# A change to a kernel

A Trainium2 kernel in raw Bass. Each change is traced through the code before it is run; then its result is given, and at the end why.

## The inputs

The reference program's inputs, by name, type and shape:

~~~text
x: float32 [16, 64, 512]
ctx_4096: float32 [16, 64, 512]
pos_BxS2: int32 [16, 64]
mask_BxSxS2_ik0: int32 [16, 64, 64]
L0_xattn_Wq: float32 [64, 64]
L0_xattn_bq: float32 [64]
L0_xattn_Wk: float32 [64, 64]
L0_xattn_bk: float32 [64]
L0_xattn_Wv: float32 [64, 64]
L0_xattn_bv: float32 [64]
L0_xattn_Wo: float32 [64, 64]
L0_xattn_bo: float32 [64]
L0_ffn_gate_w: float32 [512, 8]
L0_ffn_expert_w: float32 [8, 512, 512]
L1_ffn_gate_w: float32 [512, 8]
L1_ffn_up_w: float32 [512, 1024]
L1_ffn_down_w: float32 [1024, 512]
L1_ffn_fc1_w: float32 [512, 256]
L1_ffn_fc2_w: float32 [256, 512]
L1_ffn_expert_w: float32 [256, 256]
L1_ffn_ln_gamma: float32 [512]
L1_ffn_ln_beta: float32 [512]
L2_xattn_Wq: float32 [512, 4096]
L2_xattn_Wk: float32 [512, 1024]
L2_xattn_Wv: float32 [512, 1024]
L2_xattn_Wo: float32 [4096, 512]
L2_ffn_weight: float32 [512, 512]
L2_ffn_bias: float32 [512]
L2_ffn_centroids: float32 [64, 512]
L2_ffn_assignments: int32 [512]
L3_xattn_Wq: float32 [512, 512]
L3_xattn_bq: float32 [512]
L3_xattn_Wk: float32 [512, 512]
L3_xattn_bk: float32 [512]
L3_xattn_Wv: float32 [512, 512]
L3_xattn_bv: float32 [512]
L3_xattn_interference: float32 [16, 4, 4]
L3_xattn_amp: float32 [1]
L3_xattn_Wo: float32 [512, 512]
L3_xattn_bo: float32 [512]
L3_ffn_c1_w: float32 [16, 512]
L3_ffn_c2_w: float32 [1792, 16]
L3_ffn_w1: float32 [1792, 512]
L3_ffn_w2t: float32 [1792, 512]
~~~

## The kernel

This version passes the check below. Parts that the changes do not touch are left out, as marked.

~~~python
from contextlib import ExitStack
import numpy as np
import concourse.bass as bass
from concourse import mybir
F32 = mybir.dt.float32
F32R = mybir.dt.float32r
I32 = mybir.dt.int32
U32 = mybir.dt.uint32
ALU = mybir.AluOpType
ACT = mybir.ActivationFunctionType
AX = mybir.AxisListType.X
P = 128
B, S, D = 16, 64, 512
NT = B * S // P
# ... lines 15 to 19 left out
H0, WIN = 8, 16
HD0 = S // H0
PADL = WIN // 2
KW = D + WIN - 1
# ... lines 24 to 107 left out
X, XT, CT, C, CONST = 0, 4096, 8192, 12288, 16384
# ... lines 109 to 111 left out
R = (SMALL + 1024 + 7) // 8 * 8
# ... lines 113 to 119 left out
    def __init__(self, sem, base=0, total=None):
        self.sem, self.base, self.total = sem, base, total
# ... lines 122 to 124 left out
class Machine:
# ... lines 126 to 130 left out
        self.bank = ctx.enter_context(nc.psum_tensor("banks", [P, 8, 512], F32))
# ... lines 132 to 136 left out
    def sem(self, name, total=None):
        if self.fresh:
            self.fresh -= 1
            s = Sem(self.ctx.enter_context(self.nc.semaphore(name)), 0, total)
        else:
            old = self.spare.pop(0)
            s = Sem(old.sem, old.base + old.total, total)
        if total:
            self.spare.append(s)
        return s
    def buf(self, name, at, words, dtype=F32):
        assert at + words <= WORDS and at % 8 == 0
        return self.nc.alloc_sbuf_tensor_at(name, [P, words], dtype, offset=self.at + 4 * at)
    def use(self, name, words, split=0):
        self.words = words
        self.plain = self.buf(name, R, words)
        self.split = self.buf(name + "_split", R + words, split, F32R) if split else None
    def f(self, at, n, *shape):
        if at < R:
            t = self.A[:, at:at + n]
        elif at < R + self.words:
            t = self.plain[:, at - R:at - R + n]
        else:
            return self.r(at, n, *shape).bitcast(F32)
        return shaped(t, shape)
    def r(self, at, n, *shape):
        at -= R + self.words
        assert at >= 0
        return shaped(self.split[:, at:at + n], shape)
    def const(self, name):
        lo, hi = CONST_AT[name]
        return self.A[:, CONST + lo:CONST + hi]
    def load(self, sp, to, src, sem, part=P):
        sp.dma_start(self.f(to, src.shape[-1])[0:part, :], src).then_inc(sem.sem, 16)
    def own(self, v, ins):
        ins.then_inc(self.vector_self.sem, 1)
        self.vector_own += 1
        v.wait_ge(*self.vector_self(self.vector_own))
    def moments(self, v, norm, t):
        f = self.f
        self.own(v, v.bn_stats(f(STAT + 6 * t, 6), f(X + t * D, D)))
        ins = v.bn_aggr(f(MEAN + 2 * t, 2), f(STAT + 6 * t, 6))
        if t % 4 == 3:
            self.own(v, ins)
            var = f(MEAN + 2 * (t - 3), 8, 4, 2)[:, :, 1]
            v.tensor_scalar(f(RSTD + t - 3, 4), var, EPS, None, ALU.add).then_inc(self.var_done.sem, 1)
    def rsqrt(self, g, norm):
        if norm == 0:
            g.wait_ge(*self.half_set(1))
        for h in range(2):
            self.rsqrt_half(g, norm, h)
    def rsqrt_half(self, g, norm, h):
        f = self.f
        g.wait_ge(*self.var_done(2 * norm + h + 1))
        g.tensor_tensor(f(RSTD + 4 * h, 4), f(RSTD + 4 * h, 4), f(HALVES, 4), ALU.pow).then_inc(self.rstd_done.sem, 1)
    def scale(self, v, norm, xn):
        f = self.f
        for t in range(NT):
            if t % 4 == 0:
                v.wait_ge(*self.rstd_done(2 * norm + t // 4 + 1))
            v.tensor_scalar(f(xn + t * D, D), f(X + t * D, D), f(MEAN + 2 * t, 1), f(RSTD + t, 1), ALU.subtract,
                            ALU.mult).then_inc(self.xn_done.sem, 1)
def mm(pe, dst, lhsT, rhs, k=0, n=1):
    return pe.matmul(dst, lhsT=lhsT, rhs=rhs, start=(k == 0), stop=(k == n - 1))
def mm3(pe, dst, lhsT, rhs, k, n):
    for x, (i, j) in enumerate(((0, 0), (0, 1), (1, 0))):
        s = pe.matmul(dst, lhsT=lhsT[i], rhs=rhs[j], start=(k == 0 and x == 0), stop=(k == n - 1 and x == 2))
    return s
def turn4(m, pe, b, src):
    for c in range(DC):
        s = pe.transpose(m.bank[:, b, c * P:(c + 1) * P], src[:, c * P:(c + 1) * P], m.const("ident"))
    return s
def attn0(m):
    f, r, A, bank, dram = m.f, m.r, m.A, m.bank, m.dram
    Q0, K0, V0 = XT, R, R + NT * KW
    TOP, PROD = V0 + NT * KW, CT
    DOTS = TOP + D
    ATT = DOTS + WIN * D
    SELT = ATT + 2 * WIN * D
    AV, PAIRS, SUM = K0, 4, PROD
    m.use("window", 2 * NT * KW + (1 + WIN) * D, 2 * WIN * D + 2 * P)
    w0_in, x_in, c_in, const_in = (m.sem(n) for n in ("w0_in", "x_in", "c_in", "const_in"))
    pads_set, proj_mm, proj_out = (m.sem(n, k) for n, k in (("pads_set", 4), ("proj_mm", 24), ("proj_out", 24)))
    prod_v, prod_g, dots_mm, dots_out = (
        m.sem(n, k) for n, k in (("prod_v", 80), ("prod_g", 48), ("dots_mm", 128), ("dots_out", 16)))
    top_done, sub_v, sub_g, exp_done = (
        m.sem(n, k) for n, k in (("top_done", 1), ("sub_v", 2), ("sub_g", 2), ("exp_done", 4)))
    sum_done, att_v, att_g, hi_done = (
        m.sem(n, k) for n, k in (("sum_done", 4), ("att_v", 2), ("att_g", 2), ("att_hi", 4)))
    low_v, low_g = m.sem("att_low_v", 3), m.sem("att_low_g", 1)
    selt_done, wide_mm, av_done, pair_done, out_mm = (
        m.sem(n, k) for n, k in (("selt_done", 8), ("wide_mm", 128), ("av_done", 128), ("pair_done", 64),
                                 ("out0_mm", 64)))
    add_done = m.sem("add0_done")
    todo = [(j, t) for t in range(NT) for j in (1, 2)] + [(0, t) for t in range(NT)]
    ON_G = (1, 4, 6)
    ON_V = tuple(t for t in range(NT) if t not in ON_G)
    cuts = [slice(c * P, (c + 1) * P) for c in range(4)]
    order = (1, 0, 3, 2)
    scale0 = HD0 ** -0.5
    bias0 = f(W0 + 4 * P, 4)
    dots = f(DOTS, WIN * D, WIN, D)
    hi, lo = r(ATT, WIN * D, WIN, D), r(ATT + WIN * D, WIN * D, WIN, D)
    def over_w(at, cut):
        return f(at, D)[:, cut].unsqueeze(1).broadcast_to([P, WIN, P])
    def sync(sp):
        m.load(sp, W0, dram["w0"], w0_in)
        m.load(sp, X, dram["x"], x_in)
        m.load(sp, C, dram["c"], c_in)
        m.load(sp, CONST, dram["const"], const_in)
    def tensor(pe):
        pe.wait_ge(*w0_in(16))
        pe.wait_ge(*c_in(16))
        for n, (j, t) in enumerate(todo):
            if n >= 8:
                pe.wait_ge(*proj_out(n - 7))
            if j == 0:
                pe.wait_ge(*m.xn_done(t + 1))
            src = XT if j == 0 else C
            mm(pe, bank[:, n % 8, :], f(W0 + j * P, P), f(src + t * D, D)).then_inc(proj_mm.sem, 1)
        pe.wait_ge(*const_in(16))
        pe.wait_ge(*proj_out(24))
        at = CONST + CONST_AT["selw"][0] + P - 16
        for w in range(WIN):
            if w >= 2:
                pe.wait_ge(*dots_out(w - 1))
            for t in range(NT):
                if t in ON_G:
                    pe.wait_ge(*prod_g(w * len(ON_G) + ON_G.index(t) + 1))
                else:
                    pe.wait_ge(*prod_v(w * len(ON_V) + ON_V.index(t) + 1))
                sel = A[:, at - 16 * (t % 2):at - 16 * (t % 2) + 32]
                mm(pe, bank[t // 2 * 32:t // 2 * 32 + 32, w % 2, :], sel, f(PROD + t * D, D), t % 2,
                   2).then_inc(dots_mm.sem, 1)
        pe.wait_ge(*low_v(3))
        pe.wait_ge(*low_g(1))
        def to_out(k):
            t = k // (WIN // 2)
            pe.wait_ge(*pair_done(k + 1))
            if k % (WIN // 2) == 0 and t >= 2:
                pe.wait_ge(*add_done(t - 1))
            mm(pe, bank[:, 4 + t % 2, :], f(W0 + 3 * P, P), f(AV + 2 * (k % PAIRS) * D, D), k % (WIN // 2),
               WIN // 2).then_inc(out_mm.sem, 1)
        for n in range(NT * WIN):
# ... lines 281 to 288 stand in the diff
            s.then_inc(wide_mm.sem, 1)
            if n % 2 and n >= 5:
                to_out((n - 5) // 2)
        to_out(NT * WIN // 2 - 2)
        to_out(NT * WIN // 2 - 1)
    def vector(v):
        v.wait_ge(*x_in(16))
        for t in range(NT):
            m.moments(v, 0, t)
        m.scale(v, 0, XT)
        v.wait_ge(*proj_out(24))
        v.wait_ge(*pads_set(4))
        v.memset(f(TOP, D), -3e38)
        for w in range(WIN):
            for t in ON_V:
                if w:
                    v.wait_ge(*dots_mm(NT * (w - 1) + t + 1))
                v.tensor_tensor(f(PROD + t * D, D), f(Q0 + t * D, D), f(K0 + t * KW + w, D),
                                ALU.mult).then_inc(prod_v.sem, 1)
            if w % 2:
                for u in (w - 2, w - 1):
                    if u >= 0:
                        v.wait_ge(*dots_out(u + 1))
                        m.own(v, v.tensor_tensor(f(TOP, D), f(TOP, D), f(DOTS + u * D, D), ALU.max))
        v.wait_ge(*dots_out(WIN))
        s = v.tensor_tensor(f(TOP, D), f(TOP, D), f(DOTS + (WIN - 1) * D, D), ALU.max)
        s.then_inc(top_done.sem, 1)
        v.wait_ge(*top_done(1))
        for c in (1, 3):
            v.tensor_tensor(dots[:, :, cuts[c]], dots[:, :, cuts[c]], over_w(TOP, cuts[c]),
                            ALU.subtract).then_inc(sub_v.sem, 1)
        for c in order:
            cut = cuts[c]
            v.wait_ge(*exp_done(c + 1))
            m.own(v, v.tensor_reduce(f(SUM, D)[:, cut], dots[:, :, cut].rearrange("p w t -> p t w"), axis=AX, op=ALU.add))
            s = v.reciprocal(f(SUM, D)[:, cut], f(SUM, D)[:, cut])
            s.then_inc(sum_done.sem, 1)
            if c in (1, 2):
                v.wait_ge(*sum_done(order.index(c) + 1))
                v.tensor_tensor(dots[:, :, cut], dots[:, :, cut], over_w(SUM, cut), ALU.mult).then_inc(att_v.sem, 1)
        for n, c in enumerate(order):
            if c != 2:
# ... lines 331 to 344 stand in the diff
        v.wait_ge(*out_mm((t + 1) * WIN // 2))
        x = f(X + t * D, D)
        v.scalar_tensor_tensor(x, bank[:, 4 + t % 2, :], bias0[:, 3:4], x, ALU.add, ALU.add).then_inc(add_done.sem, 1)
    def pool(g):
        g.memset(f(HALVES, NT), -0.5).then_inc(m.half_set.sem, 1)
        for at in (K0, V0):
            kv = f(at, NT * KW, NT, KW)
            g.memset(kv[:, :, 0:PADL], 0.0).then_inc(pads_set.sem, 1)
            g.memset(kv[:, :, PADL + D:KW], 0.0).then_inc(pads_set.sem, 1)
        m.rsqrt(g, 0)
        g.wait_ge(*proj_out(24))
        g.wait_ge(*pads_set(4))
        for w in range(WIN):
            for t in ON_G:
                if w:
                    g.wait_ge(*dots_mm(NT * (w - 1) + t + 1))
                g.tensor_tensor(f(PROD + t * D, D), f(Q0 + t * D, D), f(K0 + t * KW + w, D),
                                ALU.mult).then_inc(prod_g.sem, 1)
        g.wait_ge(*top_done(1))
        for c in (0, 2):
            g.tensor_tensor(dots[:, :, cuts[c]], dots[:, :, cuts[c]], over_w(TOP, cuts[c]),
                            ALU.subtract).then_inc(sub_g.sem, 1)
        for c in (0, 3):
            g.wait_ge(*sum_done(order.index(c) + 1))
            g.tensor_tensor(dots[:, :, cuts[c]], dots[:, :, cuts[c]], over_w(SUM, cuts[c]), ALU.mult).then_inc(att_g.sem, 1)
        g.wait_ge(*hi_done(4))
        g.tensor_tensor(lo[:, :, cuts[2]], dots[:, :, cuts[2]], hi[:, :, cuts[2]].bitcast(F32),
# ... lines 372 to 378 stand in the diff
        for n, (j, t) in enumerate(todo):
            act.wait_ge(*proj_mm(n + 1))
            to = (Q0 + t * D, K0 + t * KW + PADL, V0 + t * KW + PADL)[j]
            act.activation(f(to, D), bank[:, n % 8, :], ACT.Identity, bias=bias0[:, j:j + 1]).then_inc(proj_out.sem, 1)
        for w in range(WIN):
            act.wait_ge(*dots_mm(NT * (w + 1)))
            act.activation(f(DOTS + w * D, D), bank[:, w % 2, :], ACT.Copy).then_inc(dots_out.sem, 1)
        for c, cut in enumerate(cuts):
            if c % 2:
                act.wait_ge(*sub_v(c // 2 + 1))
            else:
                act.wait_ge(*sub_g(c // 2 + 1))
            act.activation(dots[:, :, cut], dots[:, :, cut], ACT.Exp, scale=scale0).then_inc(exp_done.sem, 1)
        for n, c in enumerate(order):
            if c in (1, 2):
                act.wait_ge(*att_v(1 if c == 1 else 2))
            else:
                act.wait_ge(*att_g(1 if c == 0 else 2))
            act.activation(hi[:, :, cuts[c]], dots[:, :, cuts[c]], ACT.Copy).then_inc(hi_done.sem, 1)
        for t in range(NT):
            if t >= 2:
                act.wait_ge(*wide_mm(WIN * (t - 1)))
            at = CONST + CONST_AT["selt"][0] + t * P
            act.activation(r(SELT + t % 2 * P, P), f(at, P), ACT.Copy).then_inc(selt_done.sem, 1)
    m.end = add_done(NT)
    return tensor, vector, scalar, pool, sync
def gate_rows(m, act, mm_sem, mm_at, out_sem, to):
    for h in range(2):
        act.wait_ge(*mm_sem(mm_at + h + 1))
        act.activation(m.f(to + h * HALF, HALF)[0:E0, :], m.bank[0:E0, 4 + h, :], ACT.Copy).then_inc(out_sem.sem, 1)
def gate_turn(m, pe, rows_done, turned, to):
    pe.wait_ge(*rows_done(2))
    for t in range(NT):
        s = pe.transpose(m.bank[:, 7, t * E0:(t + 1) * E0], m.f(to + t * P, P)[0:E0, :], m.const("ident")[0:E0, 0:E0])
    s.then_inc(turned.sem, 1)
def ffn0(m):
    f, r, A, bank, dram = m.f, m.r, m.A, m.bank, m.dram
    LOT = DC * D
    XN, WREP = R, R + 4096
    GATE = R + 4096 + 128
    LOG = GATE + 32
    TOP8, IDX, TMP = LOG + 64, LOG + 128, LOG + 192
    STAGED = R + 6144
    XTS = R + 12288
    EXS = XTS + 8192
    GS = EXS + 4096
    m.use("experts", 12288, 16384)
    gate_in, ct_in = m.sem("gate0_in"), m.sem("ct_in")
    expert_in = [m.sem(f"expert_in{j}") for j in range(3)]
    xlo = m.sem("ffn0_xlo", NT)
    ghi, glo, gate_mm, rows_done, gate_turned = (
        m.sem(f"ffn0_{n}", k) for n, k in (("ghi", 1), ("glo", 1), ("gate_mm", 2), ("rows", 2), ("gturned", 1)))
    gap_done, frac_done, wrep_done = m.sem("ffn0_gap", 1), m.sem("ffn0_frac", 1), m.sem("ffn0_wrep", 1)
    ehi, elo, expert_mm = (m.sem(f"ffn0_{n}", k) for n, k in (("ehi", E0), ("elo", E0), ("expert_mm", E0 * NT)))
    x_done = m.sem("ffn0_x")
    start = m.end
    xs = [r(XTS + x * DC * N, DC * N, DC, N) for x in (0, 1)]
    m.ct_in = ct_in
    def es(e, c):
        return [r(EXS + e % 2 * 2 * LOT + x * LOT + c * D, D) for x in (0, 1)]
    def sync(sp):
        sp.wait_ge(*start)
        m.load(sp, GATE, dram["gate0"], gate_in)
        for e in range(3):
            m.load(sp, STAGED + e * LOT, dram["expert0"][:, e * LOT:(e + 1) * LOT], expert_in[e])
        m.load(sp, CT, dram["ct"], ct_in)
        for e in range(3, E0):
            sp.wait_ge(*elo(e - 2))
            m.load(sp, STAGED + e % 3 * LOT, dram["expert0"][:, e * LOT:(e + 1) * LOT], expert_in[e % 3])
    def tensor(pe):
        pe.wait_ge(*start)
        for t in range(NT):
            pe.wait_ge(*m.xn_done(8 + t + 1))
            if t >= 4:
                pe.wait_ge(*xlo(t - 3))
            turn4(m, pe, t % 4, f(XN + t * D, D)).then_inc(m.turned.sem, 1)
        pe.wait_ge(*xlo(NT))
        pe.wait_ge(*glo(1))
        for h in range(2):
            for c in range(DC):
# ... lines 459 to 553 left out
def attn1(m):
    f, A, bank, dram = m.f, m.A, m.bank, m.dram
# ... lines 556 to 562 left out
    wide_mm, q_done, o_mm, x_done = (m.sem(f"attn1_{n}") for n in ("wide_mm", "q", "o_mm", "x"))
# ... lines 564 to 568 left out
    def tensor(pe):
# ... lines 570 to 589 left out
        def widen(t):
# ... lines 591 to 593 left out
            mm(pe, bank[:, t % 2, :], A[:, at:at + P], f(KE, D)).then_inc(wide_mm.sem, 1)
# ... lines 595 to 603 left out
    def vector(v):
# ... lines 605 to 618 left out
        def query(t):
            v.wait_ge(*wide_mm(t + 1))
# ... lines 621 to 650 left out
    f, bank, dram = m.f, m.bank, m.dram
# ... lines 652 to 782 left out
    f, r, bank, dram, nc = m.f, m.r, m.bank, m.dram, m.nc
# ... lines 784 to 1173 left out
    f, bank, dram = m.f, m.bank, m.dram
# ... lines 1175 to 1280 left out
def attn3(m):
    f, A, bank, dram = m.f, m.A, m.bank, m.dram
# ... lines 1283 to 1312 left out
    def tensor(pe):
# ... lines 1314 to 1330 left out
        def feature_rows(w, src, first):
            for i in range(DC * 2):
                T, h, n = i // 2, i % 2, first + i
# ... lines 1334 to 1443 left out
    def scalar(act):
# ... lines 1445 to 1452 left out
        def feature_rows(w, dst, first, done):
            for i in range(DC * 2):
                T, h, n = i // 2, i % 2, first + i
# ... lines 1456 to 1533 left out
    f, bank, dram = m.f, m.bank, m.dram
# ... lines 1535 to 1822 left out
~~~

## The check

Each version is built for the chip and then run in the instruction-level simulator with its race detector on. The run must end, and the outputs must be finite and agree with the reference within bounds. A version can fail by a data race, a semaphore race, a deadlock, NaN or inf, wrong values, a read of memory that it has not written, or a refusal by the build. The simulator fills memory that was never written with NaN and refuses most reads of bytes that still belong to an earlier tile. The race detector takes semaphore waits and drains, with what follows from them, as order. Queue order serves between TensorE's matmuls and transposes, except in the row-tile case below; on another engine it does not order a compute instruction's write after an earlier compute instruction's read, whatever the distance. It also counts as data races, when nothing orders them, two engines on one PSUM bank and 32-partition quadrant, reads included; two matmuls from different row tiles of one tiling mode into one bank and quadrant; and two Pool instructions in which different Q7 cores both read or both write the same 16 partitions, the cores being counted from each operand's start partition. A wait on an engine's compute instruction covers its earlier compute instructions. Most reads of SBUF or PSUM bytes last written under another tensor's name are refused, padding included.

## Change 1, to the kernel above

~~~diff
--- before.py
+++ after.py
@@ -281,8 +281,8 @@
             t, w = n // WIN, n % WIN
             if w == 0:
                 pe.wait_ge(*selt_done(t + 1))
-            if n >= 4:
-                pe.wait_ge(*av_done(n - 3))
+            if n >= 4 and n % 2 == 0:
+                pe.wait_ge(*av_done(n // 2 - 1))
             for x in (0, 1):
                 s = pe.matmul(bank[:, n % 4, :], lhsT=r(SELT + t % 2 * P, P), rhs=r(ATT + x * WIN * D + w * D, D),
                               start=x == 0, stop=x == 1)
@@ -331,14 +331,17 @@
                 v.wait_ge(*hi_done(n + 1))
                 v.tensor_tensor(lo[:, :, cuts[c]], dots[:, :, cuts[c]], hi[:, :, cuts[c]].bitcast(F32),
                                 ALU.subtract).then_inc(low_v.sem, 1)
-        for n in range(NT * WIN):
-            t, w, k = n // WIN, n % WIN, n // 2
-            v.wait_ge(*wide_mm(n + 1))
+        for k in range(NT * WIN // 2):
+            n = 2 * k
+            t, w = n // WIN, n % WIN
+            v.wait_ge(*wide_mm(n + 2))
             if k >= PAIRS:
                 v.wait_ge(*out_mm(k - PAIRS + 1))
-            v.tensor_tensor(f(AV + n % (2 * PAIRS) * D, D), bank[:, n % 4, :], f(V0 + t * KW + w, D),
+            first = f(V0 + t * KW + w, D)
+            both = bass.AP(first.tensor, first.offset, [list(first.ap[0]), [1, 2], [1, D]])
+            v.tensor_tensor(f(AV + 2 * (k % PAIRS) * D, 2 * D, 2, D), bank[:, n % 4:n % 4 + 2, :], both,
                             ALU.mult).then_inc(av_done.sem, 1)
-            if w == 5 and t:
+            if w == 6 and t:
                 add(v, t - 1)
         add(v, NT - 1)
     def add(v, t):
@@ -372,7 +375,7 @@
                         ALU.subtract).then_inc(low_g.sem, 1)
         for k in range(NT * WIN // 2):
             at = AV + 2 * (k % PAIRS) * D
-            g.wait_ge(*av_done(2 * k + 2))
+            g.wait_ge(*av_done(k + 1))
             g.tensor_tensor(f(at, D), f(at, D), f(at + D, D), ALU.add).then_inc(pair_done.sem, 1)
     def scalar(act):
         act.wait_ge(*w0_in(16))
~~~

### Trace

1. The diff, in its order.
- Hunk 1 (PE, lines 281-288): the wait before a wide matmul is made for even `n` only, on `av_done(n // 2 - 1)`. It guards banks 0-3.
- Hunk 2 (Vector, lines 331-344): 128 products of one bank become 64 products of two banks. The operands are `bank[:, n % 4:n % 4 + 2, :]`, a hand-built pattern `both` over V, and an AV slot of 2·512 words. The wait is `wide_mm(n + 2)`, and `add` moves from `w == 5` to `w == 6`.
- Hunk 3 (Pool, line 378): `av_done(2 * k + 2)` becomes `av_done(k + 1)`.
- Not in the diff: the declaration `("av_done", 128)`.

2. Is `both` in bounds? `first` is `f(V0 + t * KW + w, D)`, with KW = 512 + 15 = 527. The pattern is partition, then [1, 2], then [1, 512], so row 0 starts at w and row 1 at w + 1. The largest w is 14, so row 1 covers 15 to 526, the last word of that t's block. For t = 7 this ends at V0 + 8·527 - 1, inside `plain`. Those words are the Activation output at PADL..PADL+511 plus Pool's pads 0..7 and 520..526, all awaited through `proj_out(24)` and `pads_set(4)`. Dim 0 carries the partitions and the later steps stay in the row. The overlap is in a read, which is harmless.

3. Are the operands legal for Vector? There is one PSUM input and one SBUF input, all fp32, with a [128, 2, 512] shape on each. The Trainium skill (Advanced Engine Details and Errata) says trn2 may read several PSUM banks with one instruction. The bank slices are 0:2 and 2:4, as n % 4 is 0 or 2, so nothing runs past bank 3. The output is `f(AV + 2 * (k % PAIRS) * D, 2 * D, 2, D)`. AV = K0 = R, and the last slot ends at R + 4096, below V0 = R + 4216. It overlaps neither V nor another tensor name.

4. Can PE overwrite a bank still being read? n = 0..3 fill banks 0..3. n = 4 waits for `av_done(1)`, the product k = 0 that read banks 0 and 1. n = 5 writes bank 1 without a new wait and is covered by the same count. n = 6 waits for `av_done(2)`, which covers banks 2 and 3. At n = 64 the wait is `av_done(31)`, k = 30, which read n = 60 and 61 in banks 0 and 1. At n = 126 it is `av_done(62)`, k = 61, for n = 122 and 123. All match.

5. Does Vector read a bank before it is complete? k = 0 waits for `wide_mm(2)`, k = 63 for `wide_mm(128)`. The increment sits on the x = 1 matmul of each n, so both banks are finished. No PE write is in those banks until the matching `av_done`.

6. Can the AV slots race? k = 4 reuses slot 0 and waits for `out_mm(1)`, i.e. `to_out(0)` has read it. That matmul itself waited for `pair_done(1)`, so Pool's read and write are over too. k = 63 waits for `out_mm(60)`, giving pair 59 on slot 3, and 63 % 4 = 3. Pool's `av_done(k + 1)` comes after both halves of slot k. The first writes land on old K words. Their readers, the products on both engines, end before `dots_mm(128)`, which leads through `dots_out`, exp and hi/low to `wide_mm`. Ordered.

7. Can this pipeline lock within attn0? At n = 5 PE does `to_out(0)`, which needs pair 0, which needs product 0 and `wide_mm(2)`: already issued. Product k needs `out_mm(k - 3)`, i.e. `to_out(k - 4)` at n = 2k - 3, before wide n = 2k. For t = 1, `add(v, 0)` follows k = 11 (n = 22, w = 6) and waits for `out_mm(8)`, `to_out(7)` at n = 19. `to_out(16)` at n = 37 needs `add_done(1)`, supplied after k = 11. The general case: `add(t - 1)` follows k = 8t + 3 and waits for `out_mm(8t)`, issued at n = 16t + 3; PE reaches n = 16t + 7 with products only through 8t + 1. The last `add` waits for `out_mm(64)`, made after the loop. No cycle.

8. Bank conflicts with `add`: it reads bank 4 + (t - 1) % 2 while PE writes 4 + t % 2. The next group in the former bank waits on `add_done`. Closed by `if k % (WIN // 2) == 0 and t >= 2`.

9. What about the count kept by the allocator? `av_done` is made by `m.sem("av_done", 128)`, so `total` is 128, and `if total: self.spare.append(s)` puts it on the spare list. When the fresh ones are used up, `old = self.spare.pop(0)` gives `Sem(old.sem, old.base + old.total, total)`. Its base becomes old base + 128. The changed kernel increments it once per k: 64 times. The physical value at the end of attn0 is base + 64, not base + 128.

10. What would a reuser see? Its first wait is for a value 1 above base + 128, while the first increment takes the value to base + 65. The wait needs 64 increments more than the code supplies ahead of it. A producer-consumer pair of later phases would then stand still. Unchanged totals agree elsewhere: `wide_mm` still gets 128, `pair_done` 64, `out_mm` 64.

11. Is this entry reached? The initial `fresh` and most later `m.sem` calls are left out. The printed attn0 puts pads_set, proj_mm, proj_out, prod_v, prod_g, dots_mm, dots_out, top_done, sub_v, sub_g, exp_done, sum_done, att_v, att_g, hi_done, att_low_v, att_low_g, selt_done, wide_mm ahead: 19 entries, then `av_done` as about the 20th. attn0 takes 27 semaphores and ffn0 close to 20, and several more attn and ffn phases follow up to line 1822. ffn0 also carries totals, while the printed attn1 names have none. That fits a pool whose reuse runs past attn0's entries, though the printed lines do not prove it.

12. Weighing. The local data flow, banks and slots hold; the riskiest new read, the two-bank product, is closed by `v.wait_ge(*wide_mm(n + 2))`. The remaining fault is the stale total of 128 against 64 increments. It is met once a later phase takes over that semaphore, on every schedule, and would leave a wait that is never met. The forecast is a deadlock in a later phase, with a pass left open should reuse stop before the 20th entry.

Verdict before the run: it deadlocks (chance of passing: 27 in 100).

### Result

The version deadlocked.

~~~text
DeadlockException: Deadlock detected!
simulate(): machine quiescent with 55 timeline(s) still parked — deadlock:
  core 0 I-11229: parked on SemWait { wait: SyncWait { sync_type: semaphore, id: 139, ant_name: Some("ffn0_xlo"), wait_mode: sem_ge_imm, wait_value: Some(9), wait_reg: None }, receive_overhead_ns: 29 }
  core 0 I-11249
~~~

## Trying a fix

Steps 9 and 10 found it: `("av_done", 128)` against 64 increments. In the cut message `ffn0_xlo` waits for 9, below 128, so it is likely not the reuser itself but held up behind one. The repair must supply a total of 64.

~~~diff
--- before.py
+++ after.py
@@ -226,5 +226,5 @@
     low_v, low_g = m.sem("att_low_v", 3), m.sem("att_low_g", 1)
     selt_done, wide_mm, av_done, pair_done, out_mm = (
-        m.sem(n, k) for n, k in (("selt_done", 8), ("wide_mm", 128), ("av_done", 128), ("pair_done", 64),
+        m.sem(n, k) for n, k in (("selt_done", 8), ("wide_mm", 128), ("av_done", 64), ("pair_done", 64),
                                  ("out0_mm", 64)))
     add_done = m.sem("add0_done")
~~~

With a total of 64 the next base equals the value that the 64 products leave, so a reuser's waits are met by its own increments. The waits inside attn0 never ask for more than `av_done(64)`, and no other total changes. The bank, slot and `add` orders were recounted and hold. What remains is the chance that the parked `ffn0_xlo`, whose producer stands in left-out lines, has another cause, or that a later fault was hidden. Chance of passing: 91 in 100.

The patched version passed the check.

The pass confirms that a total of 64 cures the fault, at its only declaration; the patched version was not run on a chip. Nothing of the change is given up: the two-bank products and the halved waits stay, and no order is added. That the reuser sits ahead of `ffn0_xlo` was marked as likely and rests on left-out lines; the run does not show which semaphore it is.

## Why change 1 failed

The rule comes from the code: `old.base + old.total` is the next user's zero, so a declared total must equal the increments made. Before the change, 128 products with one increment each matched the declared 128. An unreachable semaphore wait would hang a chip too: the Trainium skill's page "Debugging Trainium Hangs" lists unsatisfiable semaphore waits as a cause.

The trace in hindsight. The forecast was right. Steps 9 and 10 decided it, and they hold. The recounts hold too: 19 entries precede `av_done` among attn0's totals, attn0 makes 27 semaphores, and `to_out(7)` comes at n = 19. Step 11 rested on left-out lines, since the initial `fresh` is not printed, and inferred that reuse reaches this entry. The two runs, which differ only in this total, settle that doubt. The same two-bank product and waits stand in the patched version, which supports steps 2 to 8 under the simulator.

To carry over. When a change merges instructions and so alters how often a semaphore is incremented, compare the new count with every declared total, because a recycling allocator derives the next user's base from it.
